# A change to a kernel

A Trainium2 kernel in raw Bass. Each change is traced through the code before it is run; then its result is given, and at the end why.

## The inputs

From the reference program:

~~~python
kernel_name = 'mk_dlrm_tower_d1_rec_r8_4e91fe'
~~~

The reference program's inputs, by name, type and shape:

~~~text
dense_ctx: float32 [512, 16]
ids: int32 [512, 39]
tbl_0: float32 [125000, 16]
tbl_1: float32 [1250, 16]
tbl_2: float32 [1000, 16]
tbl_3: float32 [1000, 16]
tbl_4: float32 [1250, 16]
tbl_5: float32 [12500, 16]
tbl_6: float32 [12500, 16]
tbl_7: float32 [1250, 16]
tbl_8: float32 [1000, 16]
tbl_9: float32 [1250, 16]
tbl_10: float32 [1000, 16]
tbl_11: float32 [1000, 16]
tbl_12: float32 [1000, 16]
tbl_13: float32 [12500, 16]
tbl_14: float32 [12500, 16]
tbl_15: float32 [1000, 16]
tbl_16: float32 [1000, 16]
tbl_17: float32 [1250, 16]
tbl_18: float32 [12500, 16]
tbl_19: float32 [125000, 16]
tbl_20: float32 [1250, 16]
tbl_21: float32 [1250, 16]
tbl_22: float32 [12500, 16]
tbl_23: float32 [12500, 16]
tbl_24: float32 [125000, 16]
tbl_25: float32 [1000, 16]
tbl_26: float32 [1000, 16]
tbl_27: float32 [1250, 16]
tbl_28: float32 [12500, 16]
tbl_29: float32 [125000, 16]
tbl_30: float32 [1250, 16]
tbl_31: float32 [1250, 16]
tbl_32: float32 [12500, 16]
tbl_33: float32 [125000, 16]
tbl_34: float32 [125000, 16]
tbl_35: float32 [12500, 16]
tbl_36: float32 [125000, 16]
tbl_37: float32 [125000, 16]
tbl_38: float32 [1000, 16]
W_top1: float32 [400, 512]
b_top1: float32 [512]
W_top2: float32 [512, 256]
b_top2: float32 [256]
W_top3: float32 [256, 1]
L0_rec_w0: float32 [1521, 128]
L0_rec_w1: float32 [4992, 128]
L0_rec_w2: float32 [4992, 128]
L0_rec_b0: float32 [128]
L0_rec_b1: float32 [128]
L0_rec_b2: float32 [128]
~~~

## The kernel

This version passes the check below. Parts that the changes do not touch are left out, as marked.

~~~python
from contextlib import ExitStack
import concourse.bass as bass
from concourse import mybir
ALU = mybir.AluOpType
ACT = mybir.ActivationFunctionType
F32 = mybir.dt.float32
I32 = mybir.dt.int32
AX_X = mybir.AxisListType.X
P = 128
BATCH = 512
FIELDS = 39
EMB = 16
UNITS = 128
LAYERS = 3
TILE_B = 32
TILES = BATCH // TILE_B
N = TILE_B * EMB
H = N // 2
GROUP = P // TILE_B
GROUPS = -(-FIELDS // GROUP)
LAST_GROUP = FIELDS - GROUP * (GROUPS - 1)
# ... lines 22 to 38 stand in the diff
    return out
CHUNKS = chunks()
NCH = len(CHUNKS)
XB_ROW = [sum(n for _, _, n in CHUNKS[:c]) for c in range(NCH + 1)]
FIRST_P = PLAIN_IN.index(0)
LAST_P = NCH - 1 - PLAIN_IN[::-1].index(0)
NP = PAIRS // 2
STEPS = 2 * NCH
RING = 14
RING_AT = [0, 3, 6, 10, 0, 3, 7, 11, 0, 4, 8, 11, 0, 3, 7, 11, 0, 4, 8, 0, 4, 10]
def ring_back(s):
    n = CHUNKS[s % NCH][2]
    for d in range(1, STEPS + 1):
        r = (s - d) % STEPS
        if RING_AT[r] < RING_AT[s] + n and RING_AT[s] < RING_AT[r] + CHUNKS[r % NCH][2]:
# ... lines 54 to 63 stand in the diff
def build(nc, ids_in, base_in, masks_in, table, xt, xq, dense_t, w0a, w0b, w1, w2, b0, b1, b2,
          wt1, bt1, wt2, bt2, wt3, out):
    ctx = ExitStack()
    with ctx:
        def sb(name, shape, dt=F32):
            return ctx.enter_context(nc.sbuf_tensor(name, shape, dt))
        def pb(name):
            return ctx.enter_context(nc.psum_tensor(name, [P, N], F32))
        def sem(name):
            return ctx.enter_context(nc.semaphore(name))
# ... lines 74 to 80 stand in the diff
        x3 = sb("x3", [WIDE, N])
        xr = sb("xr", [WIDE, STEPS0, N])
        xb = sb("xb", [P, FIELDS, N])
        z = sb("z", [P, RING, N])
        sums = sb("sums", [P, SUM_SLOTS, 3, 2, H])
        w0_sb = sb("w0_sb", [WIDE, STEPS0, UNITS])
        w_sb = [None, sb("w1_sb", [P, FIELDS, UNITS]), sb("w2_sb", [P, FIELDS, UNITS])]
        s_sb = [None, sb("s1_sb", [P, 3, PAIRS, UNITS // 2]), sb("s2_sb", [P, 3, PAIRS, UNITS // 2])]
        bias = sb("bias", [P, LAYERS])
        ones = sb("ones", [P, UNITS // 2])
        traw0 = sb("traw0", [P, N])
        raw12 = sb("raw12", [P, N])
        sq = sb("sq", [P, 2, N])
        v = sb("v", [P, N])
        cross = sb("cross", [P, N])
        ssum = sb("ssum", [P, LAYERS, TILE_B])
        inv = sb("inv", [P, LAYERS, TILE_B])
        rnorm = sb("rnorm", [P, LAYERS, TILE_B])
        feat = sb("feat", [P, TILES + LAYERS - 1, LAYERS, TILE_B])
        bt1_sb = sb("bt1_sb", [P, TOP1 // P])
        bt2_sb = sb("bt2_sb", [P, TOP2 // P])
        wt3_sb = sb("wt3_sb", [P, TOP2 // P])
# ... lines 103 to 109 stand in the diff
        acc0 = pb("acc0")
        acc = [None, pb("acc1"), pb("acc2")]
        mix_ps = pb("mix_ps")
        p7_ps = pb("p7_ps")
        t_ps = [pb("t0_ps"), pb("t1_ps")]
        nrm_ps = pb("nrm_ps")
# ... lines 116 to 125 stand in the diff
        w_loaded = [None, sem("w1_loaded"), sem("w2_loaded")]
        bias_loaded, small_loaded = sem("bias_loaded"), sem("small_loaded")
        w0_ready = sem("w0_ready")
        s_step = [None, sem("s1_step"), sem("s2_step")]
        ones_ready, pads_ready = sem("ones_ready"), sem("pads_ready")
        x3_loaded, x3_copied = sem("x3_loaded"), sem("x3_copied")
        xr_loaded = [sem(f"xr_loaded{g}") for g in range(len(LOADS0))]
        xb_loaded = [sem(f"xb_loaded{c}") for c in range(NCH)]
        z0_ready = sem("z0_ready")
        z_ready, z_used = sem("z_ready"), sem("z_used")
        sums_ready = sem("sums_ready")
        acc0_ready = sem("acc0_ready")
        cross_ready, p1_ready, u2_ready = sem("cross_ready"), sem("p1_ready"), sem("u2_ready")
        v_step, v_used = sem("v_step"), sem("v_used")
        scaled_ready = sem("scaled_ready")
        t1_ready, t0_ready = sem("t1_ready"), sem("t0_ready")
# ... lines 142 to 147 stand in the diff
        h1_acc, h1_ready = sem("h1_acc"), sem("h1_ready")
        h2_acc, h2_ready = sem("h2_acc"), sem("h2_ready")
        y_acc, y_ready, y_written = sem("y_acc"), sem("y_ready"), sem("y_written")
        def at_first(i):
            return isinstance(i, int) and i == 0
        def chunks_to(i, k, c):
            return STEPS * i + (k - 1) * NCH + c + 1
        def mix_no(i, k):
# ... lines 156 to 166 stand in the diff
                        pool.wait_ge(xt_written, 64 * i)
                        pool.wait_ge(mixed_ready, i)
                    nc.gpsimd.tensor_tensor(rows_of[:, :], ids_sb[:, bass.ts(i, GROUPS)], base_sb[:, :],
                                            ALU.add).then_inc(rows_ready, 1)
                    pool.wait_ge(rows_ready, i + 1)
                    pool.sem_inc(rows_seen, 1)
                for g in groups:
# ... lines 174 to 188 stand in the diff
                                        ALU.add).then_inc(mixed_ready, 1)
            def pair_sums(i, k, c):
                p = CHUNKS[c][1]
                at = RING_AT[(k - 1) * NCH + c]
                n = (k - 1) * NP + p
                b11, t3 = z[:, at:at + 2, N1], z[:, at:at + 2, N2]
                b2 = z[:, at + 2:at + 4, :].rearrange("p r (h n) -> p h r n", h=2)
                t2, t41 = sums[:, n % SUM_SLOTS, 0, :, :], sums[:, n % SUM_SLOTS, 1:3, :, :]
                pool.wait_ge(z_ready, chunks_to(i, k, c))
                before = [(kk, cc) for kk in (1, 2) for cc in range(NCH) if CHUNKS[cc][0] == "P"]
# ... lines 199 to 201 left out
                elif not at_first(i):
                    pool.wait_ge(z_used, chunks_to(i - 1, kk, cc))
                done = 2 * (2 * NP * i + n)
                nc.gpsimd.tensor_tensor(t2, t3, b11, ALU.add).then_inc(sums_ready, 1)
                pool.wait_ge(sums_ready, done + 1)
                t2_twice = t2.rearrange("p (a r) n -> p a r n", a=1).broadcast_to([P, 2, 2, H])
                nc.gpsimd.tensor_tensor(t41, b2, t2_twice, ALU.subtract).then_inc(sums_ready, 1)
            def tile(i, mix=True, gathers=True, last=False):
                for k in (1, 2):
                    for c in range(NCH):
# ... lines 212 to 218 left out
                        if k == 2 and c == LAST_P and gathers:
                            gather(i + 2, range(5, GROUPS))
                        if k == 2 and c == FIRST_P + 1 and last:
                            nc.gpsimd.memset(xb[:, 3:5, :], 0.0).then_inc(pads_ready, 1)
            gather(0, range(GROUPS))
            mix_rows(0)
            gather(1, range(GROUPS))
            tile(0)
            with pool.Fori(1, TILES - 2) as i:
                tile(i)
            tile(TILES - 2, gathers=False)
            tile(TILES - 1, mix=False, gathers=False, last=True)
        @block.sync
# ... lines 232 to 268 stand in the diff
                             bass.AP(src.tensor, src.offset, [[0, P], [1, rows * N]])).then_inc(xb_loaded[c], 16)
            def load_chunk(i, c):
                t, d, rows = CHUNKS[c]
                plain = xt[bass.ds(i, 1), :, :].rearrange("a m n -> (a m) n")
                mix = xq[bass.ds(i, 1), :, :].rearrange("a m n -> (a m) n")
                if t == "D":
                    load_rows(c, plain, d, rows, XB_ROW[c])
                else:
                    load_rows(c, mix, 2 * d, 2, XB_ROW[c])
                    load_rows(c, plain, pair_fields(d)[0][1], 2, XB_ROW[c] + 2)
# ... lines 279 to 285 stand in the diff
            sp.dma_start(w_sb[2][:, :, :], w2.rearrange("(m h) o -> h m o", h=P)).then_inc(w_loaded[2], 16)
            write_rows(1)
            write_mixed(1)
            sp.wait_ge(xt_written, 128)
            sp.wait_ge(acc0_ready, 1)
            load_layer0(1)
            def load_fields(i):
                sp.wait_ge(xq_written, 16 * (i + 1))
                for c in range(NCH):
                    sp.wait_ge(z_ready, chunks_to(i - 1, 2, c))
                    load_chunk(i, c)
            with sp.Fori(1, TILES - 1) as i:
# ... lines 298 to 300 left out
                sp.wait_ge(xt_written, 64 * (i + 2))
                sp.wait_ge(acc0_ready, i + 1)
                load_layer0(i + 1)
            load_fields(TILES - 1)
            sp.wait_ge(z_ready, chunks_to(TILES - 1, 2, 0))
            sp.dma_start(wt1_sb, wt1[0:LAYERS * P, :].rearrange("(k p) o -> p k o", p=P)
                         ).then_inc(small_loaded, 16)
# ... lines 308 to 315 stand in the diff
        @block.scalar
        def _(act):
            for k, b in enumerate((b0, b1, b2)):
                act.dma_start(bias[:, k:k + 1], b.rearrange("(p a) -> p a", a=1)).then_inc(bias_loaded, 16)
            act.wait_ge(ones_ready, 1)
# ... lines 321 to 329 stand in the diff
                          allow_slow_non_contiguous=True).then_inc(small_loaded, 16)
            act.dma_start(wt3_sb[:, :], wt3.rearrange("(k p) a -> p (k a)", p=P),
                          allow_slow_non_contiguous=True).then_inc(small_loaded, 16)
            def evacuate0(i):
                act.wait_ge(acc0_ready, i + 1)
                if not at_first(i):
                    act.wait_ge(t0_ready, i)
                    act.wait_ge(feat_ready, i)
                nc.scalar.activation(sq[:, 0, :], acc0[:, :], ACT.Square, bias=bias[:, 0:1]).then_inc(sq_ready[0], 1)
# ... lines 339 to 346 stand in the diff
                act.wait_ge(z_used, chunks_to(i, k, LAST_P))
                if not (at_first(i) and k == 1):
                    act.wait_ge(v_step, 5 * n)
                    act.wait_ge(v_used, n)
                nc.scalar.copy(cross[RIGHT, N2], mix_ps[LEFT, N2]).then_inc(cross_ready, 1)
                nc.scalar.copy(p7_ps[RIGHT, N2], mix_ps[LEFT, N1]).then_inc(cross_ready, 1)
                act.wait_ge(v_step, 5 * n + 2)
                nc.scalar.copy(cross[LEFT, N1], cross[RIGHT, N2]).then_inc(u2_ready, 1)
                nc.scalar.copy(v[LEFT, N1], mix_ps[RIGHT, N1]).then_inc(p1_ready, 1)
            def evacuate1(i, last=False):
                act.wait_ge(v_used, mix_no(i, 1) + 1)
                if not last:
                    act.wait_ge(z0_ready, len(LOADS0) * (i + 2))
                nc.scalar.copy(t_ps[1][:, :], raw12[:, :]).then_inc(t1_ready, 1)
                if not at_first(i):
                    act.wait_ge(ssum_ready[2], i)
                nc.scalar.activation(sq[:, 1, :], raw12[:, :], ACT.Square).then_inc(sq_ready[1], 1)
            def evacuate2(i):
                act.wait_ge(scaled_ready, i + 1)
                act.wait_ge(ssum_ready[1], i + 1)
                nc.scalar.activation(sq[:, 1, :], raw12[:, :], ACT.Square, bias=bias[:, 2:3]).then_inc(sq_ready[2], 1)
                nc.scalar.activation(raw12[:, :], raw12[:, :], ACT.Identity,
                                     bias=bias[:, 2:3]).then_inc(raw_ready[2], 1)
            def square_root(event, k0, k1):
                act.wait_ge(nrm_ready, event + 1)
                nc.scalar.activation(root[:, k0:k1, :], nrm[:, k0:k1, :], ACT.Sqrt).then_inc(root_ready, 1)
            def tile(i, first=False, last=False):
                if not first:
# ... lines 375 to 382 left out
                square_root(i + 1, *layers_of(first, last))
            evacuate0(0)
            square_root(0, 0, 1)
            tile(0, first=True)
            with act.Fori(1, TILES - 1) as i:
                tile(i)
            tile(TILES - 1, last=True)
# ... lines 390 to 396 stand in the diff
                                     bias=bt1_sb[:, j:j + 1]).then_inc(h1_ready, 1)
            for j in range(TOP2 // P):
                act.wait_ge(h2_acc, j + 1)
                nc.scalar.activation(h2[:, j, :], t_ps[j][:, :], ACT.Relu,
                                     bias=bt2_sb[:, j:j + 1]).then_inc(h2_ready, 1)
            act.wait_ge(y_acc, 1)
            nc.scalar.copy(y_sb, nrm_ps[0:1, :]).then_inc(y_ready, 1)
        @block.vector
        def _(dve):
            def over_d(x):
# ... lines 407 to 435 stand in the diff
                        xr[0:n, k0:k1, :], ALU.mult).then_inc(z0_ready, 1)
            def products(i, k, c):
                s = (k - 1) * NCH + c
                (kind, _, n), at = CHUNKS[c], RING_AT[s]
                if c == 0:
# ... lines 441 to 444 left out
                if back <= s:
                    dve.wait_ge(z_used, STEPS * i + s - back + 1)
                elif not at_first(i):
                    dve.wait_ge(z_used, STEPS * (i - 1) + s - back + 1 + STEPS)
                nc.vector.tensor_tensor(
                    z[:, at:at + n, :],
                    t_ps[k - 1][:, :].rearrange("p (a n) -> p a n", a=1).broadcast_to([P, n, N]),
                    xb[:, XB_ROW[c]:XB_ROW[c] + n, :], ALU.mult).then_inc(z_ready, 1)
            def shared_sums(i, k):
                n = mix_no(i, k)
                dve.wait_ge(cross_ready, 2 * n + 1)
                nc.vector.tensor_tensor(cross[RIGHT, N2], cross[RIGHT, N2], mix_ps[RIGHT, N1],
                                        ALU.add).then_inc(v_step, 1)
                dve.wait_ge(v_step, 5 * n + 1)
                nc.vector.tensor_tensor(cross[RIGHT, N2], cross[RIGHT, N2], mix_ps[RIGHT, N2],
                                        ALU.add).then_inc(v_step, 1)
                dve.wait_ge(v_step, 5 * n + 2)
                dve.wait_ge(cross_ready, 2 * n + 2)
                nc.vector.tensor_tensor(v[RIGHT, N1], cross[RIGHT, N2], p7_ps[RIGHT, N1], ALU.add).then_inc(v_step, 1)
                dve.wait_ge(v_step, 5 * n + 3)
                nc.vector.tensor_tensor(v[RIGHT, N2], v[RIGHT, N1], p7_ps[RIGHT, N2], ALU.add).then_inc(v_step, 1)
                dve.wait_ge(u2_ready, n + 1)
                nc.vector.tensor_tensor(v[LEFT, N2], cross[LEFT, N1], mix_ps[LEFT, N1], ALU.add).then_inc(v_step, 1)
            def add_shared(i, k):
                n = mix_no(i, k)
                dve.wait_ge(z_used, chunks_to(i, k, NCH - 1))
                dve.wait_ge(v_step, 5 * n + 5)
                dve.wait_ge(p1_ready, n + 1)
                if k == 1:
                    nc.vector.scalar_tensor_tensor(raw12[:, :], acc[1][:, :], bias[:, 1:2], v[:, :],
                                                   ALU.add, ALU.add).then_inc(v_used, 1)
                else:
                    nc.vector.tensor_tensor(acc[2][:, :], acc[2][:, :], v[:, :], ALU.add).then_inc(v_used, 1)
# ... lines 478 to 492 stand in the diff
                nc.vector.tensor_tensor(prod[:, k0:k1, :], nrm[:, k0:k1, :], inv[:, k0:k1, :],
                                        ALU.mult).then_inc(norm_step, 1)
                dve.wait_ge(norm_step, 4 * event + 2)
                nc.vector.scalar_tensor_tensor(half[:, k0:k1, :], prod[:, k0:k1, :], -0.5, inv[:, k0:k1, :],
                                               ALU.mult, ALU.mult).then_inc(norm_step, 1)
                dve.wait_ge(norm_step, 4 * event + 3)
                nc.vector.scalar_tensor_tensor(rnorm[:, k0:k1, :], half[:, k0:k1, :], 1.5, inv[:, k0:k1, :],
                                               ALU.add, ALU.mult).then_inc(norm_step, 1)
                dve.wait_ge(norm_step, 4 * event + 4)
                cols = feat[:, bass.ds(event, 1), :, :].rearrange("p a k b -> p (a k) b")
                nc.vector.tensor_tensor(cols[:, k0:k1, :], dsum[:, k0:k1, :], rnorm[:, k0:k1, :],
                                        ALU.mult).then_inc(feat_ready, 1)
            def scale0(i):
                nc.vector.scalar_tensor_tensor(by_sample(t_ps[0][:, :]), by_sample(acc0[:, :]), bias[:, 0:1],
                                               over_d(rnorm[:, 0, :]), ALU.add, ALU.mult).then_inc(t0_ready, 1)
            def tile(i, first=False, last=False):
                for c in range(NCH):
                    products(i, 1, c)
                    if c == 2 and not first:
                        shared_sums(i - 1, 2)
                    if c == 5 and not first:
# ... lines 514 to 525 stand in the diff
                    products(i, 2, c)
                    if c == 4:
                        norm_sums(1, i)
                    if c == 6 and not last:
                        norm_sums(0, i + 1)
                    if c == 10:
                        normalize(i + 1, *layers_of(first, last))
                        if not last:
# ... lines 534 to 547 stand in the diff
                tile(i)
# ... lines 549 to 556 stand in the diff
                if not at_first(i):
                    pe.wait_ge(raw_ready[0], i)
                    pe.wait_ge(t0_ready, i)
                for g, (k0, k1) in enumerate(LOADS0):
                    pe.wait_ge(z0_ready, len(LOADS0) * i + g + 1)
                    for k in range(k0, k1):
                        n = WIDE if k < STEPS0 - 1 else NARROW
                        for o in (LEFT, RIGHT):
                            last = nc.tensor.matmul(acc0[o, :], w0_sb[0:n, k, o], xr[0:n, k, :],
                                                    start=(k == 0), stop=(k == STEPS0 - 1))
                last.then_inc(acc0_ready, 1)
            def direct(i, k, c):
                _, field, n = CHUNKS[c]
                at = RING_AT[(k - 1) * NCH + c]
                for r in range(n):
                    for o in (LEFT, RIGHT):
                        last = nc.tensor.matmul(acc[k][o, :], w_sb[k][:, field + r, o], z[:, at + r, :],
                                                start=(c == 0 and r == 0), stop=(c == NCH - 1 and r == n - 1),
                                                skip_group_check=True)
                last.then_inc(z_used, 1)
            def pairs(i, k, c):
                p = CHUNKS[c][1]
                at = RING_AT[(k - 1) * NCH + c]
                n = (k - 1) * NP + p
                slot = n % SUM_SLOTS
                first, final = c == FIRST_P, c == LAST_P
# ... lines 583 to 585 left out
                for r, (a, b) in enumerate(pair_fields(p)):
                    s4 = s_sb[k][:, 2, 2 * p + r, :]
                    block(acc[k], LEFT, N1, w_sb[k][:, b, LEFT], z[:, at + 2 + r, N1])
                    block(mix_ps, RIGHT, N1, w_sb[k][:, a, LEFT], z[:, at + r, N1], first and r == 0, final and r == 1)
                    block(acc[k], LEFT, N2, s4, z[:, at + 2 + r, N2])
                    block(p7_ps, RIGHT, N1, w_sb[k][:, a, RIGHT], z[:, at + r, N2], first and r == 0, final and r == 1)
                done = 2 * (2 * NP * i + n)
                pe.wait_ge(sums_ready, done + 1)
                block(mix_ps, LEFT, N2, s_sb[k][:, 1, 2 * p, :], sums[:, slot, 0, 0, :], first, final)
                block(mix_ps, RIGHT, N2, s_sb[k][:, 1, 2 * p + 1, :], sums[:, slot, 0, 1, :], False, final)
                pe.wait_ge(sums_ready, done + 2)
                for r, (a, b) in enumerate(pair_fields(p)):
                    block(mix_ps, LEFT, N1, s_sb[k][:, 0, 2 * p + r, :], sums[:, slot, 2, r, :], False, final and r == 1)
                    last = block(acc[k], RIGHT, N1, w_sb[k][:, b, RIGHT], sums[:, slot, 1, r, :])
                last.then_inc(z_used, 1)
            def layer(i, k, chunks, first=False):
                for c in chunks:
                    if c == 0 and not at_first(i):
                        if k == 1:
                            pe.wait_ge(v_used, mix_no(i - 1, 1) + 1)
# ... lines 606 to 612 stand in the diff
                    pe.wait_ge(z_ready, chunks_to(i, k, c))
                    if CHUNKS[c][0] == "D":
                        direct(i, k, c)
                    else:
                        pairs(i, k, c)
            def add_partitions(event, k0, k1):
                for k in range(k0, k1):
                    pe.wait_ge(ssum_ready[k], event - k + 1)
                if not at_first(event):
                    pe.wait_ge(feat_ready, event)
                for o in (LEFT, RIGHT):
                    last = nc.tensor.matmul(nrm_ps[o, k0 * TILE_B:k1 * TILE_B], ones[:, :],
                                            ssum[:, k0:k1, :].rearrange("p k b -> p (k b)"),
                                            start=True, stop=True)
                last.then_inc(nrm_ready, 1)
            def tile(i, first=False, last=False):
                layer(i, 1, range(NCH), first)
                if not last:
                    layer0(i + 1)
# ... lines 632 to 638 stand in the diff
            tile(0, first=True)
# ... lines 640 to 646 stand in the diff
            for j in range(TOP1 // P):
                o = slice(j * P, (j + 1) * P)
                if j == 2:
                    pe.wait_ge(v_step, 5 * mix_no(TILES, 1))
                    pe.wait_ge(p1_ready, mix_no(TILES, 1))
                    add_partitions(TILES + 1, 2, 3)
# ... lines 653 to 659 stand in the diff
                nc.tensor.matmul(h1_ps[j][:, :], wt1_sb[:, LAYERS - 1, o], feat[:, LAYERS - 1:LAYERS - 1 + TILES, LAYERS - 1, :],
                                 start=False, stop=True).then_inc(h1_acc, 1)
            for k in range(TOP1 // P):
                pe.wait_ge(h1_ready, k + 1)
                for j in range(TOP2 // P):
                    last = nc.tensor.matmul(t_ps[j][:, :], wt2_sb[:, k, j * P:(j + 1) * P], h1[:, k, :],
                                            start=(k == 0), stop=(k == TOP1 // P - 1))
                    if k == TOP1 // P - 1:
# ... lines 668 to 673 left out
def kernel(**inputs):
    import numpy as np
# ... lines 676 to 678 left out
    a = {name: np.ascontiguousarray(v) for name, v in inputs.items()}
    tables = [a[f"tbl_{f}"] for f in range(FIELDS)]
    vocab = [t.shape[0] for t in tables]
    starts = np.concatenate([[0], np.cumsum(vocab)])[:FIELDS]
    ids = np.zeros((BATCH, GROUPS * GROUP), np.int32)
    ids[:, :FIELDS] = a["ids"]
    ids = ids.reshape(TILES, TILE_B, GROUPS, GROUP).transpose(3, 1, 0, 2).reshape(P, TILES * GROUPS)
    base = np.zeros(GROUPS * GROUP, np.int32)
    base[:FIELDS] = starts
    base = np.repeat(base.reshape(GROUPS, GROUP).T, TILE_B, axis=0)
    w0 = a["L0_rec_w0"].reshape(FIELDS, FIELDS, UNITS)
    w0a, w0b = (np.zeros((WIDE, STEPS0, UNITS), np.float32) for _ in range(2))
    h = np.arange(FIELDS)
# ... lines 692 to 701 stand in the diff
        "w1": a["L0_rec_w1"], "w2": a["L0_rec_w2"], "b0": a["L0_rec_b0"], "b1": a["L0_rec_b1"],
        "b2": a["L0_rec_b2"], "wt1": a["W_top1"], "bt1": a["b_top1"], "wt2": a["W_top2"], "bt2": a["b_top2"],
        "wt3": a["W_top3"],
    }
    nc = bacc.Bacc("TRN2", target_bir_lowering=False, num_devices=1, dynamic_dma_scratch_size=4096)
    t = {n: nc.dram_tensor(f"in_{n}", v.shape, mb.dt.from_np(v.dtype), kind="ExternalInput").ap()
         for n, v in ins.items()}
    xt = nc.dram_tensor("xt", [TILES, XT_ROWS, N], mb.dt.float32, kind="Internal").ap()
    xq = nc.dram_tensor("xq", [TILES, PAIRS, N], mb.dt.float32, kind="Internal").ap()
    out = nc.dram_tensor("out_y", [BATCH, 1], mb.dt.float32, kind="ExternalOutput").ap()
    build(nc, t["ids"], t["base"], t["masks"], t["table"], xt, xq, t["dense_t"], t["w0a"], t["w0b"], t["w1"], t["w2"],
          t["b0"], t["b1"], t["b2"], t["wt1"], t["bt1"], t["wt2"], t["bt2"], t["wt3"], out)
    r = run(nc, [{f"in_{n}": v for n, v in ins.items()}], core_ids=[0])
    return r.results[0]["out_y"]
~~~

## The check

Each version is built for the chip and then run in the instruction-level simulator with its race detector on. The run must end, and the outputs must be finite and agree with the reference within bounds. A version can fail by a data race, a semaphore race, a deadlock, NaN or inf, wrong values, a read of memory that it has not written, or a refusal by the build. The simulator fills memory that was never written with NaN and refuses most reads of bytes that still belong to an earlier tile.

## Change 1, to the kernel above

~~~diff
--- before.py
+++ after.py
@@ -22,17 +22,16 @@
 SHIFTS = FIELDS // 2 + 1
 PER_STEP = 3
 STEPS0 = -(-SHIFTS // PER_STEP)
-SHIFT_OF = [[PER_STEP * k + j + 1 for j in range(PER_STEP)] for k in range(STEPS0 - 1)] + [[SHIFTS - 1, 0]]
+SHIFT_OF = [[k + STEPS0 * j for j in range(PER_STEP) if k + STEPS0 * j < SHIFTS] for k in range(STEPS0)]
 WIDE = PER_STEP * FIELDS
-NARROW = 2 * FIELDS
+NARROW = len(SHIFT_OF[-1]) * FIELDS
 XT_ROWS = FIELDS + SHIFTS - 1
 LOADS0 = [(0, 2), (2, 4), (4, 6), (6, 7)]
 PAIR_GROUPS = 3
-PAIRED = 2 * GROUP * PAIR_GROUPS
-PAIRS = PAIRED // 2
+PAIRS = GROUP * PAIR_GROUPS
 PLAIN_IN = [3, 3, 0, 0, 3, 0, 0, 3, 0, 0, 3]
 def chunks():
-    out, field, p = [], PAIRED, 0
+    out, field, p = [], 2 * PAIRS, 0
     for n in PLAIN_IN:
         out.append(("D", field, n) if n else ("P", p, 4))
         field, p = field + n, p + (not n)
@@ -54,10 +53,12 @@
             return d
 RING_BACK = [ring_back(s) for s in range(STEPS)]
 SUM_SLOTS = 2
+QUADS = [q for q in ((0, PAIRS // GROUP, GROUP), (PAIRS // GROUP, 1, PAIRS % GROUP)) if q[2]]
 LEFT, RIGHT = slice(0, UNITS // 2), slice(UNITS // 2, UNITS)
 N1, N2 = slice(0, H), slice(H, N)
 TOP1, TOP2 = 512, 256
 DENSE = 16
+DENSE_AT = 32
 def pair_fields(p):
     q, j = p // 2, 2 * (p % 2)
     return [(2 * GROUP * q + j + r, 2 * GROUP * q + GROUP + j + r) for r in range(2)]
@@ -74,7 +75,7 @@
         ids_sb = sb("ids_sb", [P, TILES * GROUPS], I32)
         base_sb = sb("base_sb", [P, GROUPS], I32)
         rows_of = sb("rows_of", [P, GROUPS], I32)
-        masks = sb("masks", [P, 2, PAIR_GROUPS, EMB])
+        masks = sb("masks", [P, 2])
         gathered = sb("gathered", [P, GROUPS, EMB])
         masked = sb("masked", [P, PAIR_GROUPS, EMB])
         mixed = sb("mixed", [P, PAIR_GROUPS, EMB])
@@ -103,7 +104,7 @@
         warm = sb("warm", [P, 1])
         w0m = z[0:WIDE, 0:2, :].rearrange("p a n -> p (a n)")[:, 0:STEPS0 * UNITS].rearrange(
             "p (k o) -> p k o", k=STEPS0)
-        wt1_sb, wt1d_sb, dense_sb = xb[:, 0:3, :], xb[:, 3, :], xb[:, 4, :]
+        wt1_sb, wt1d_sb, dense_sb = xb[:, 0:3, :], xb[:, 3, 0:P], xb[:, 4, :]
         wt2_sb = xb[:, 5:7, :].rearrange("p a n -> p (a n)").rearrange("p (k o) -> p k o", o=TOP2)
         h1, h2 = z[:, 0:4, :], z[:, 4:6, :]
         y_sb = traw0[0:1, :]
@@ -116,10 +117,11 @@
         nrm, root, prod, half, dsum = (
             nrm_ps[:, r * LAYERS * TILE_B:(r + 1) * LAYERS * TILE_B].rearrange("p (k b) -> p k b", k=LAYERS)
             for r in range(5))
+        dsum_alone = t_ps[1][:, 0:LAYERS * TILE_B].rearrange("p (k b) -> p k b", k=LAYERS)
         h1_ps = [acc0, acc[1], mix_ps, p7_ps]
-        ids_loaded = sem("ids_loaded")
+        ids_loaded, masks_loaded = sem("ids_loaded"), sem("masks_loaded")
         rows_ready, rows_seen = sem("rows_ready"), sem("rows_seen")
-        rows_gathered = sem("rows_gathered")
+        rows_gathered, last_gathered = sem("rows_gathered"), sem("last_gathered")
         mixed_step, mixed_ready = sem("mixed_step"), sem("mixed_ready")
         xt_written, xq_written = sem("xt_written"), sem("xq_written")
         w0a_loaded, w0b_loaded = sem("w0a_loaded"), sem("w0b_loaded")
@@ -142,6 +144,7 @@
         sq_ready = [sem(f"sq_ready{k}") for k in range(LAYERS)]
         raw_ready = [sem("raw_ready0"), None, sem("raw_ready2")]
         ssum_ready = [sem(f"ssum_ready{k}") for k in range(LAYERS)]
+        dsum_ready = sem("dsum_ready")
         nrm_ready, root_ready = sem("nrm_ready"), sem("root_ready")
         norm_step = sem("norm_step")
         feat_ready = sem("feat_ready")
@@ -156,11 +159,22 @@
             return 2 * i + k - 1
         def layers_of(first=False, last=False):
             return (1 if last else 0), (2 if first else 3)
+        def load_x(engine, i):
+            blk = xt[bass.ds(i, 1), :, :].rearrange("a m n -> (a m) n")
+            src = bass.AP(blk.tensor, blk.offset, [[0, PER_STEP], [N, FIELDS], [1, N]])
+            engine.dma_start(x3[:, :], src).then_inc(x3_loaded, 16)
+        def load_shifted(engine, i, g):
+            k0, k1 = LOADS0[g]
+            shifts = len(SHIFT_OF[k1 - 1])
+            blk = xt[bass.ds(i, 1), :, :].rearrange("a m n -> (a m) n")
+            src = bass.AP(blk.tensor, blk.offset + k0 * N, [[STEPS0 * N, shifts], [N, FIELDS], [1, (k1 - k0) * N]])
+            engine.dma_start(xr[0:shifts * FIELDS, k0:k1, :].rearrange("p k n -> p (k n)"),
+                             src).then_inc(xr_loaded[g], 16)
         block = ctx.enter_context(nc.Block())
         @block.gpsimd
         def _(pool):
             nc.gpsimd.memset(ones[:, :], 1.0).then_inc(ones_ready, 1)
-            pool.wait_ge(ids_loaded, 48)
+            pool.wait_ge(ids_loaded, 32)
             def gather(i, groups):
                 if groups[0] == 0:
                     if not at_first(i):
@@ -174,15 +188,20 @@
                     n = P if g < GROUPS - 1 else LAST_GROUP * TILE_B
                     nc.gpsimd.indirect_dma_start(
                         gathered[0:n, g, :], None, table[:, :],
-                        bass.IndirectOffsetOnAxis(rows_of[0:n, g:g + 1], 0)).then_inc(rows_gathered, 16)
+                        bass.IndirectOffsetOnAxis(rows_of[0:n, g:g + 1], 0)
+                        ).then_inc(rows_gathered if g < GROUPS - 1 else last_gathered, 16)
+            def over_row(x):
+                return x.rearrange("p (a b) -> p a b", a=1).broadcast_to([P, PAIR_GROUPS, EMB])
             def mix_rows(i):
                 both = gathered[:, 0:2 * PAIR_GROUPS, :].rearrange("p (q s) d -> p q s d", s=2)
-                pool.wait_ge(rows_gathered, 16 * GROUPS * (i + 1))
-                if not at_first(i):
+                pool.wait_ge(rows_gathered, 16 * (GROUPS - 1) * (i + 1))
+                if at_first(i):
+                    pool.wait_ge(masks_loaded, 16)
+                else:
                     pool.wait_ge(xq_written, 16 * i)
-                nc.gpsimd.tensor_tensor(masked[:, :, :], both[:, :, 1, :], masks[:, 1, :, :],
+                nc.gpsimd.tensor_tensor(masked[:, :, :], both[:, :, 1, :], over_row(masks[:, 1:2]),
                                         ALU.mult).then_inc(mixed_step, 1)
-                nc.gpsimd.tensor_tensor(mixed[:, :, :], both[:, :, 0, :], masks[:, 0, :, :],
+                nc.gpsimd.tensor_tensor(mixed[:, :, :], both[:, :, 0, :], over_row(masks[:, 0:1]),
                                         ALU.mult).then_inc(mixed_step, 1)
                 pool.wait_ge(mixed_step, 2 * i + 2)
                 nc.gpsimd.tensor_tensor(mixed[:, :, :], mixed[:, :, :], masked[:, :, :],
@@ -232,37 +251,31 @@
         def _(sp):
             sp.dma_start(ids_sb[:, :], ids_in).then_inc(ids_loaded, 16)
             sp.dma_start(base_sb[:, :], base_in).then_inc(ids_loaded, 16)
-            sp.dma_start(masks[:, :, :, :], masks_in).then_inc(ids_loaded, 16)
+            sp.dma_start(masks[:, :], masks_in).then_inc(masks_loaded, 16)
             sp.dma_start(w0m, w0b).then_inc(w0b_loaded, 16)
             sp.dma_start(w0_sb[:, :, :], w0a).then_inc(w0a_loaded, 16)
             sp.dma_start(w_sb[1][:, :, :], w1.rearrange("(m h) o -> h m o", h=P)).then_inc(w_loaded[1], 16)
             def write_rows(i):
-                sp.wait_ge(rows_gathered, 16 * GROUPS * (i + 1))
-                for first, rows in ((0, FIELDS), (FIELDS, SHIFTS - 1)):
-                    full, rest = divmod(rows, GROUP)
-                    blk = xt[bass.ds(i, 1), first:first + rows, :].rearrange("a m n -> (a m) n")
-                    sp.dma_start(blk[0:full * GROUP, :].rearrange("(g f) (b d) -> (f b) g d", f=GROUP, d=EMB),
-                                 gathered[:, 0:full, :]).then_inc(xt_written, 16)
-                    sp.dma_start(blk[full * GROUP:rows, :].rearrange("f (b d) -> (f b) d", d=EMB),
-                                 gathered[0:rest * TILE_B, full, :]).then_inc(xt_written, 16)
+                def write(first, g0, g1, fields=GROUP):
+                    blk = xt[bass.ds(i, 1), first:first + (g1 - g0 - 1) * GROUP + fields, :].rearrange(
+                        "a (g f) (b d) -> (a f b) g d", f=fields, d=EMB)
+                    sp.dma_start(blk, gathered[0:fields * TILE_B, g0:g1, :]).then_inc(xt_written, 16)
+                full, rest = divmod(SHIFTS - 1, GROUP)
+                sp.wait_ge(rows_gathered, 16 * (GROUPS - 1) * (i + 1))
+                write(0, 0, GROUPS - 1)
+                write(FIELDS, 0, full)
+                write(FIELDS + full * GROUP, full, full + 1, rest)
+                sp.wait_ge(last_gathered, 16 * (i + 1))
+                write((GROUPS - 1) * GROUP, GROUPS - 1, GROUPS, LAST_GROUP)
             def write_mixed(i):
                 sp.wait_ge(mixed_ready, i + 1)
                 blk = xq[bass.ds(i, 1), :, :].rearrange("a m n -> (a m) n")
                 sp.dma_start(blk.rearrange("(q f) (b d) -> (f b) q d", f=GROUP, d=EMB),
                              mixed[:, :, :]).then_inc(xq_written, 16)
-            def load_layer0(i, with_x3=True):
-                blk = xt[bass.ds(i, 1), :, :].rearrange("a m n -> (a m) n")
-                if with_x3:
-                    for j in range(PER_STEP):
-                        sp.dma_start(x3[j * FIELDS:(j + 1) * FIELDS, :], blk[0:FIELDS, :]).then_inc(x3_loaded, 16)
-                for g, (k0, k1) in enumerate(LOADS0[:-1]):
-                    for j in range(PER_STEP):
-                        src = bass.AP(blk.tensor, blk.offset + (PER_STEP * k0 + j + 1) * N,
-                                      [[N, FIELDS], [PER_STEP * N, k1 - k0], [1, N]])
-                        sp.dma_start(xr[j * FIELDS:(j + 1) * FIELDS, k0:k1, :], src).then_inc(xr_loaded[g], 16)
-                for j, s in enumerate(SHIFT_OF[-1]):
-                    sp.dma_start(xr[j * FIELDS:(j + 1) * FIELDS, STEPS0 - 1, :],
-                                 blk[s:s + FIELDS, :]).then_inc(xr_loaded[-1], 16)
+            def load_layer0(i):
+                load_x(sp, i)
+                for g in range(len(LOADS0)):
+                    load_shifted(sp, i, g)
             def load_rows(c, blk, first, rows, at):
                 src = blk[first:first + rows, :].rearrange("m n -> (m n)")
                 sp.dma_start(xb[:, at:at + rows, :].rearrange("p m n -> p (m n)"),
@@ -279,7 +292,8 @@
             write_rows(0)
             write_mixed(0)
             sp.wait_ge(xt_written, 64)
-            load_layer0(0, with_x3=False)
+            load_shifted(sp, 0, 0)
+            load_shifted(sp, 0, 2)
             sp.wait_ge(xq_written, 16)
             for c in range(NCH):
                 load_chunk(0, c)
@@ -308,8 +322,11 @@
             sp.wait_ge(z_ready, chunks_to(TILES - 1, 2, 2))
             sp.dma_start(wt2_sb, wt2.rearrange("(k p) o -> p k o", p=P)).then_inc(small_loaded, 16)
             sp.wait_ge(pads_ready, 1)
-            sp.dma_start(wt1d_sb[0:DENSE, :], wt1[LAYERS * P:LAYERS * P + DENSE, :]).then_inc(small_loaded, 16)
-            sp.dma_start(dense_sb[0:DENSE, :], dense_t).then_inc(small_loaded, 16)
+            for j in range(TOP1 // P):
+                r = slice(j * DENSE_AT, j * DENSE_AT + DENSE)
+                sp.dma_start(wt1d_sb[r, :], wt1[LAYERS * P:LAYERS * P + DENSE, j * P:(j + 1) * P]
+                             ).then_inc(small_loaded, 16)
+                sp.dma_start(dense_sb[r, :], dense_t).then_inc(small_loaded, 16)
             sp.wait_ge(y_ready, 1)
             sp.dma_start(out.rearrange("b a -> a b"), y_sb).then_inc(y_written, 16)
             sp.wait_ge(y_written, 16)
@@ -321,9 +338,9 @@
             nc.scalar.activation(warm[:, :], ones[:, 0:1], ACT.Sqrt)
             act.wait_ge(bias_loaded, 48)
             act.wait_ge(xt_written, 64)
-            for j in range(PER_STEP):
-                act.dma_start(x3[j * FIELDS:(j + 1) * FIELDS, :],
-                              xt[0, 0:FIELDS, :]).then_inc(x3_loaded, 16)
+            load_x(act, 0)
+            load_shifted(act, 0, 1)
+            load_shifted(act, 0, 3)
             act.dma_start(bt1_sb[:, :], bt1.rearrange("(k p) -> p k", p=P),
                           allow_slow_non_contiguous=True).then_inc(small_loaded, 16)
             act.dma_start(bt2_sb[:, :], bt2.rearrange("(k p) -> p k", p=P),
@@ -339,8 +356,11 @@
                 nc.scalar.activation(traw0[:, :], acc0[:, :], ACT.Identity,
                                      bias=bias[:, 0:1]).then_inc(raw_ready[0], 1)
             def copy_x(i):
-                act.wait_ge(x3_loaded, 16 * PER_STEP * (i + 1))
-                act.wait_ge(z_ready, STEPS * (i - 1))
+                act.wait_ge(x3_loaded, 16 * (i + 1))
+                if isinstance(i, int) and i == 1:
+                    act.wait_ge(feat_ready, 1)
+                else:
+                    act.wait_ge(z_ready, STEPS * (i - 1))
                 nc.scalar.copy(t_ps[1][0:WIDE, :], x3[:, :]).then_inc(x3_copied, 1)
             def carry(i, k):
                 n = mix_no(i, k)
@@ -390,7 +410,7 @@
             carry(TILES - 1, 2)
             evacuate2(TILES - 1)
             square_root(TILES + 1, 2, 3)
-            act.wait_ge(small_loaded, 7 * 16)
+            act.wait_ge(small_loaded, 13 * 16)
             for j in range(TOP1 // P):
                 act.wait_ge(h1_acc, j + 1)
                 nc.scalar.activation(h1[:, j, :], h1_ps[j][:, :], ACT.Relu,
@@ -407,29 +427,32 @@
                 return x.rearrange("p (b a) -> p b a", a=1).broadcast_to([P, TILE_B, EMB])
             def by_sample(x):
                 return x.rearrange("p (b d) -> p b d", d=EMB)
-            def mixed_weights(k):
-                pairs = w_sb[k][:, 0:PAIRED, :].rearrange("p (q s j) o -> p q s j o", s=2, j=GROUP)
-                a11, a21 = pairs[:, :, 0, :, LEFT], pairs[:, :, 0, :, RIGHT]
-                a12, a22 = pairs[:, :, 1, :, LEFT], pairs[:, :, 1, :, RIGHT]
-                s1, s2, s4 = (s_sb[k][:, r, :, :].rearrange("p (q j) o -> p q j o", j=GROUP) for r in range(3))
-                dve.wait_ge(w_loaded[k], 16)
-                nc.vector.tensor_tensor(s1, a21, a22, ALU.add).then_inc(s_step[k], 1)
-                dve.wait_ge(s_step[k], 1)
-                nc.vector.tensor_tensor(s2, s1, a11, ALU.subtract).then_inc(s_step[k], 1)
-                dve.wait_ge(s_step[k], 2)
-                nc.vector.tensor_tensor(s4, a12, s2, ALU.subtract).then_inc(s_step[k], 1)
-                nc.vector.tensor_tensor(a21, a11, a21, ALU.subtract).then_inc(s_step[k], 1)
+            def mixed_weights(k, part):
+                for q, groups, count in QUADS:
+                    rows = w_sb[k][:, 2 * GROUP * q:2 * GROUP * (q + groups), :].rearrange(
+                        "p (q s j) o -> p q s j o", s=2, j=GROUP)
+                    a11, a21 = rows[:, :, 0, 0:count, LEFT], rows[:, :, 0, 0:count, RIGHT]
+                    a12, a22 = rows[:, :, 1, 0:count, LEFT], rows[:, :, 1, 0:count, RIGHT]
+                    mine = slice(GROUP * q, GROUP * q + groups * count)
+                    s1, s2, s4 = (s_sb[k][:, r, mine, :].rearrange("p (q j) o -> p q j o", j=count) for r in range(3))
+                    if part:
+                        dve.wait_ge(s_step[k], part * len(QUADS))
+                    else:
+                        dve.wait_ge(w_loaded[k], 16)
+                    out_, x, y, op = [(s1, a21, a22, ALU.add), (s2, s1, a11, ALU.subtract),
+                                      (s4, a12, s2, ALU.subtract), (a21, a11, a21, ALU.subtract)][part]
+                    nc.vector.tensor_tensor(out_, x, y, op).then_inc(s_step[k], 1)
             def products0(i, groups):
                 if at_first(i):
-                    dve.wait_ge(x3_loaded, 16 * PER_STEP)
+                    dve.wait_ge(x3_loaded, 16)
                     x = x3[:, :]
                 else:
                     dve.wait_ge(x3_copied, i)
                     x = t_ps[1][0:WIDE, :]
                 for g in groups:
                     k0, k1 = LOADS0[g]
-                    loads, n = (PER_STEP, WIDE) if k1 < STEPS0 else (2, NARROW)
-                    dve.wait_ge(xr_loaded[g], 16 * loads * (i + 1))
+                    n = WIDE if k1 < STEPS0 else NARROW
+                    dve.wait_ge(xr_loaded[g], 16 * (i + 1))
                     nc.vector.tensor_tensor(
                         xr[0:n, k0:k1, :],
                         x[0:n, :].rearrange("p (a n) -> p a n", a=1).broadcast_to([n, k1 - k0, N]),
@@ -478,15 +501,23 @@
                     dve.wait_ge(v_used, n + 1)
                     nc.vector.tensor_tensor(by_sample(raw12[:, :]), by_sample(acc[2][:, :]),
                                             over_d(rnorm[:, 1, :]), ALU.mult).then_inc(scaled_ready, 1)
-            def norm_sums(k, i):
-                raw = traw0 if k == 0 else raw12
+            def sum_squares(k, i):
                 dve.wait_ge(sq_ready[k], i + 1)
+                nc.vector.tensor_reduce(ssum[:, k, :], by_sample(sq[:, min(k, 1), :]),
+                                        axis=AX_X, op=ALU.add).then_inc(ssum_ready[k], 1)
+            def sum_d(k, i, into=dsum):
                 if k != 1:
                     dve.wait_ge(raw_ready[k], i + 1)
-                nc.vector.tensor_reduce(dsum[:, k, :], by_sample(raw[:, :]), axis=AX_X, op=ALU.add)
-                nc.vector.tensor_reduce(ssum[:, k, :], by_sample(sq[:, min(k, 1), :]),
-                                        axis=AX_X, op=ALU.add).then_inc(ssum_ready[k], 1)
-            def normalize(event, k0, k1):
+                nc.vector.tensor_reduce(into[:, k, :], by_sample((traw0 if k == 0 else raw12)[:, :]),
+                                        axis=AX_X, op=ALU.add).then_inc(dsum_ready, 1)
+            def norm_sums(k, i):
+                sum_d(k, i)
+                sum_squares(k, i)
+            def normalize(event, k0, k1, dsum=dsum):
+                if k0 == 0:
+                    dve.wait_ge(dsum_ready, 1 if at_first(event) else 3 * event)
+                else:
+                    dve.wait_ge(dsum_ready, LAYERS * TILES - (2 - k0))
                 dve.wait_ge(root_ready, event + 1)
                 nc.vector.reciprocal(inv[:, k0:k1, :], root[:, k0:k1, :]).then_inc(norm_step, 1)
                 dve.wait_ge(norm_step, 4 * event + 1)
@@ -514,12 +545,12 @@
                         add_shared(i - 1, 2)
                     if c == 6 and not first:
                         norm_sums(2, i - 1)
-                    if c == 6 and first:
-                        mixed_weights(2)
+                    if c >= NCH - 4 and first:
+                        mixed_weights(2, c - NCH + 4)
                     if c == 8 and not last:
                         products0(i + 1, (0,))
                     if c == 10 and not last:
-                        products0(i + 1, (1, 2, 3))
+                        products0(i + 1, (1, 2, 3,))
                 shared_sums(i, 1)
                 add_shared(i, 1)
                 for c in range(NCH):
@@ -534,14 +565,13 @@
                             scale0(i + 1)
             dve.wait_ge(w0a_loaded, 16)
             dve.wait_ge(w0b_loaded, 16)
-            nc.vector.tensor_tensor(w0_sb[:, 0:STEPS0 - 1, :], w0_sb[:, 0:STEPS0 - 1, :],
-                                    w0m[:, 0:STEPS0 - 1, :], ALU.add).then_inc(w0_ready, 1)
-            nc.vector.tensor_tensor(w0_sb[0:FIELDS, STEPS0 - 1, :], w0_sb[0:FIELDS, STEPS0 - 1, :],
-                                    w0m[0:FIELDS, STEPS0 - 1, :], ALU.add).then_inc(w0_ready, 1)
-            mixed_weights(1)
+            nc.vector.tensor_tensor(w0_sb[:, :, :], w0_sb[:, :, :], w0m, ALU.add).then_inc(w0_ready, 1)
+            for part in range(4):
+                mixed_weights(1, part)
             products0(0, range(len(LOADS0)))
-            norm_sums(0, 0)
-            normalize(0, 0, 1)
+            sum_squares(0, 0)
+            sum_d(0, 0, dsum_alone)
+            normalize(0, 0, 1, dsum_alone)
             scale0(0)
             tile(0, first=True)
             with dve.Fori(1, TILES - 1) as i:
@@ -549,8 +579,9 @@
             tile(TILES - 1, last=True)
             shared_sums(TILES - 1, 2)
             add_shared(TILES - 1, 2)
-            norm_sums(2, TILES - 1)
-            normalize(TILES + 1, 2, 3)
+            sum_squares(2, TILES - 1)
+            sum_d(2, TILES - 1, dsum_alone)
+            normalize(TILES + 1, 2, 3, dsum_alone)
         @block.tensor
         def _(pe):
             def layer0(i):
@@ -606,7 +637,7 @@
                         else:
                             pe.wait_ge(scaled_ready, i)
                     if first and c == 0:
-                        pe.wait_ge(s_step[k], 4)
+                        pe.wait_ge(s_step[k], 4 * len(QUADS))
                     if c == FIRST_P and not (at_first(i) and k == 1):
                         pe.wait_ge(v_step, 5 * mix_no(i, k))
                         pe.wait_ge(p1_ready, mix_no(i, k))
@@ -632,7 +663,7 @@
                 layer(i, 2, range(0, 7), first)
                 add_partitions(i + 1, *layers_of(first, last))
                 layer(i, 2, range(7, NCH), first)
-            pe.wait_ge(w0_ready, 2)
+            pe.wait_ge(w0_ready, 1)
             pe.wait_ge(ones_ready, 1)
             layer0(0)
             add_partitions(0, 0, 1)
@@ -640,7 +671,7 @@
             with pe.Fori(1, TILES - 1) as i:
                 tile(i)
             tile(TILES - 1, last=True)
-            pe.wait_ge(small_loaded, 7 * 16)
+            pe.wait_ge(small_loaded, 13 * 16)
             pe.wait_ge(feat_ready, TILES + 1)
             pe.wait_ge(raw_ready[0], TILES)
             pe.wait_ge(v_used, mix_no(TILES - 1, 1) + 1)
@@ -653,7 +684,9 @@
                 for k in range(LAYERS - 1):
                     nc.tensor.matmul(h1_ps[j][:, :], wt1_sb[:, k, o], feat[:, k:k + TILES, k, :],
                                      start=(k == 0), stop=False)
-                nc.tensor.matmul(h1_ps[j][:, :], wt1d_sb[:, o], dense_sb[:, :], start=False, stop=False)
+            for j in range(TOP1 // P):
+                r = slice(j * DENSE_AT, (j + 1) * DENSE_AT)
+                nc.tensor.matmul(h1_ps[j][:, :], wt1d_sb[r, :], dense_sb[r, :], start=False, stop=False)
             pe.wait_ge(feat_ready, TILES + 2)
             for j in range(TOP1 // P):
                 o = slice(j * P, (j + 1) * P)
@@ -692,10 +725,10 @@
     for k, shifts in enumerate(SHIFT_OF):
         for j, s in enumerate(shifts):
             w0a[j * FIELDS:(j + 1) * FIELDS, k] = w0[h, (h + s) % FIELDS]
-            w0b[j * FIELDS:(j + 1) * FIELDS, k] = w0[(h + s) % FIELDS, h]
+            if s:
+                w0b[j * FIELDS:(j + 1) * FIELDS, k] = w0[(h + s) % FIELDS, h]
     second = (np.arange(P) % TILE_B >= TILE_B // 2).astype(np.float32)
-    masks = np.stack([1.0 - 2.0 * second, second], axis=1)[:, :, None, None]
-    masks = np.broadcast_to(masks, (P, 2, PAIR_GROUPS, EMB)).astype(np.float32)
+    masks = np.stack([1.0 - 2.0 * second, second], axis=1).astype(np.float32)
     ins = {
         "ids": np.ascontiguousarray(ids), "base": np.ascontiguousarray(base), "masks": np.ascontiguousarray(masks), "table": np.concatenate(tables),
         "dense_t": np.ascontiguousarray(a["dense_ctx"].T), "w0a": w0a, "w0b": w0b,
~~~

### Trace

1. Hunks in order.
- Constants: `SHIFT_OF`, `NARROW`, `PAIRS`, `QUADS`, `DENSE_AT`.
- Tensors: `masks` becomes [P, 2]; `wt1d_sb` becomes `xb[:, 3, 0:P]`; `dsum_alone` is a view of `t_ps[1]`.
- Semaphores: `masks_loaded`, `last_gathered`, `dsum_ready` are new.
- `load_x`, `load_shifted`: one DMA each into `x3` or `xr`.
- Pool: `ids_loaded` 32, split gather semaphore, broadcast masks.
- SP: `write_rows` with four writes, shorter `load_layer0`, first loads shared with ACT, eight dense loads.
- ACT: loads groups 1 and 3, `copy_x(1)` waits on `feat_ready`, `small_loaded` 13*16.
- DVE: `mixed_weights` in four parts, one w0 add, `sum_squares`/`sum_d`, waits in `normalize`.
- PE: `s_step`, `w0_ready`, dense matmuls on 32-row slices.
- Host: `w0b` skips shift 0, small masks.

2. Shifts. SHIFTS = 20 and STEPS0 = 7. The new lists are [0,7,14], [1,8,15], ... [5,12,19], [6,13], so each shift 0..19 appears once. NARROW = 78. `if s:` keeps the diagonal from being added twice, and shifts 1..19 over 39 fields name every unordered pair once. Host weights use the same `SHIFT_OF`, so weights and rows agree.

3. `load_shifted`. For g = 0 the source is `[[7N,3],[N,39],[1,2N]]` at offset 0: partition 39j+h receives rows 7j+h and 7j+h+1, which are steps 0 and 1. For g = 2 the last row is 4+14+38+1 = 57, inside XT_ROWS = 58. For g = 3 there are 2 shifts, 78 partitions and one row each, with last row 6+7+38 = 51. The matmul and product of step 6 use 0:78, so nothing unwritten is read.

4. Is the DMA legal with a [3, 39, 1024] source and a [117, 1024] destination? Element totals and walking order agree, and the SBUF side steps partitions only in dim 0, as the Trainium skill's SBUF page requires. The overlapping or step-0 side is a source; the DMA page permits a repeated source. Whether the builder insists on equal ranks is not stated. This remains a build risk, not a finding. With so few outer elements the DMA merely uses fewer engines.

5. `write_rows`. divmod(19, 4) = (4, 3). Writes cover rows 0..35 from groups 0..8, rows 39..54 from groups 0..3, rows 55..57 from group 4 partitions 0:96, and rows 36..38 from group 9 partitions 0:96. Together that is 58 rows, each once. Four increments of 16 keep 64 per tile. The rearrangement `(a f b)` has a of size 1, and f stride 512 = 32*16, so it merges.

6. Split gather semaphore. Nine gathers give 144 per tile, matching `16 * (GROUPS - 1) * (i + 1)`; the tenth gives `last_gathered` 16. Could gather(1) fill the count for tile 0? It waits `xt_written` 64, which needs the fourth write of tile 0 and hence `last_gathered` 16. The same wait protects `rows_of` and `gathered[:, 9]`. `mix_rows` reads groups 0..5 only, all under `rows_gathered`. Closed.

7. Masks. [P, 1] becomes [P, 1, 1] and broadcasts to [P, 3, 16], in SBUF on GpSimd. `mix_rows(0)` waits `masks_loaded` 16. `ids_loaded` now has two DMAs = 32. Closed.

8. x3 and xr counts. Tile 0: ACT issues `load_x` and groups 1 and 3 after `xt_written` 64, SP issues groups 0 and 2; each semaphore reaches 16. `products0(0)` waits 16 on each. SP's `load_layer0(1)` follows `acc0_ready` 1, which follows every `z0_ready` of tile 0, so overwriting x3 after DVE's direct read is ordered. For later i, `acc0_ready` i+1 implies `x3_copied` i was met. Middle trip i = 7: `16 * (7 + 1)` matches eight loads.

9. w0. `w0m` is [117, 7, 128] = 896 of 1024 columns, all loaded; `w0_sb` is loaded over its full shape. One increment matches `pe.wait_ge(w0_ready, 1)`. w0m sits in z, whose first later writer is DVE's own `products`, after DVE's wait for `s_step[1]` 1, which a DVE instruction behind this read raises.

10. `mixed_weights`. PAIRS = 12 gives QUADS = [(0, 3, 4)], length 1. Parts wait w_loaded, 1, 2, 3 and increment to 4; PE waits 4. Part 3 overwrites a21 after part 0 read it. For k = 2 the parts fall at c = 7, 8, 9, 10 of tile 0's first layer, before any `products(0, 2, c)`. Does PE need s_step[2] earlier? Only at `layer(0, 2)`, c = 0. The w2 load stands behind waits in SP's order, but none of them needs DVE or PE, so no cycle.

11. `dsum_ready`. Event 0: 1. Tile 0 adds k = 1 and k = 0: 3 = 3*1. Tile i adds three: 3(i+1) = 3*event. After tile 14 the count is 45; tile 15 adds two, 47 = 48-1. Final: 48 = 48-0. All increments come from DVE before its own wait, so no hang.

12. `dsum_alone` in `t_ps[1]`. Start: DVE writes columns 0:32 while PE may write `nrm_ps`, a different bank. The next user of `t_ps[1]` is ACT `copy_x(1)`. Could it collide with DVE's write or final read? It waits `feat_ready` 1, raised by the last multiply of `normalize(0, ...)`. Deadlock? That multiply needs `root_ready` 1, and ACT runs `square_root(0, 0, 1)` before `tile(0)`. End: k = 2 uses columns 64:96. ACT's last write there precedes `t1_ready` and DVE's products; PE's h2 writes need `h1_ready`, after `feat_ready` 18. No overlap.

13. Reversed order at the two ends: `sum_squares` first releases PE's add while `sum_d` runs. Inputs traw0 and raw12 have waits `raw_ready[k]`; evacuate0(1) overwrites traw0 only after `feat_ready` 1. In loop trips `norm_sums` keeps the old order, so dsum in `nrm_ps` is written before `ssum_ready`.

14. Dense. Pool zeroes `xb[:, 3:5, :]` and SP waits `pads_ready`; loads fill 32j..32j+15 for j = 0..3, rest zero. `small_loaded`: wt1, wt2, eight dense, bt1, bt2, wt3 = 13. Each matmul is K = 32, M = 128, at rows 32j, into its own bank `h1_ps[j]`. The collision rule for row tiles concerns one bank; the four are distinct, and the neighbours writing the same bank use all 128 rows. That leaves a full-row matmul on `h1_ps[3]` shortly ahead of the row-32 tiles, with no pair of small row tiles in one bank. Start partition 96 is permitted by the Trainium skill's TensorE page (0/32/64/96); whether the builder derives that position by itself is not printed.

15. Weighing. No count, order or shape was found wrong. The riskiest new access is `sum_d(..., dsum_alone)` in `t_ps[1]`, closed by `act.wait_ge(feat_ready, 1)`. The residual risk is a build refusal of the DMA shapes or the operand starting at partition 96. The forecast is a pass.

Verdict before the run: it passes the check (chance of passing: 77 in 100).

### Result

The version passed the check.

## Why change 1 passed

A near version failed with a data race:

~~~text
PsumBankConflict: PSUM bank conflict (core 0): PE WRITE(nrm_ps) and the earlier DVE WRITE(nrm_ps) both use PSUM bank 7, partitions 0-31, and nothing orders them: the earlier instruction is DVE instruction #11 and engine PE is only synchronized with DVE instructions through #10.
Prior Instruction I-1075 : DVE TensorReduce wait:S[raw_ready0]>=1 out=[dt.float32@nrm_ps_set+384:[[512, 128], [1, 32]]] in=[dt.float32@traw0_set:[[512, 128], [16, 32], [1, 16]]] op=AluOpType.add axis=AxisListType.X  update:S[dsum_ready0]++1
[cut]
~~~

From that version to this one (the hunks that bear on the fault; one other is left out):

~~~diff
--- before.py
+++ after.py
@@ -118,4 +118,5 @@
             nrm_ps[:, r * LAYERS * TILE_B:(r + 1) * LAYERS * TILE_B].rearrange("p (k b) -> p k b", k=LAYERS)
             for r in range(5))
+        dsum_alone = t_ps[1][:, 0:LAYERS * TILE_B].rearrange("p (k b) -> p k b", k=LAYERS)
         h1_ps = [acc0, acc[1], mix_ps, p7_ps]
         ids_loaded, masks_loaded = sem("ids_loaded"), sem("masks_loaded")
@@ -357,5 +358,8 @@
             def copy_x(i):
                 act.wait_ge(x3_loaded, 16 * (i + 1))
-                act.wait_ge(z_ready, STEPS * (i - 1))
+                if isinstance(i, int) and i == 1:
+                    act.wait_ge(feat_ready, 1)
+                else:
+                    act.wait_ge(z_ready, STEPS * (i - 1))
                 nc.scalar.copy(t_ps[1][0:WIDE, :], x3[:, :]).then_inc(x3_copied, 1)
             def carry(i, k):
@@ -498,16 +502,21 @@
                     nc.vector.tensor_tensor(by_sample(raw12[:, :]), by_sample(acc[2][:, :]),
                                             over_d(rnorm[:, 1, :]), ALU.mult).then_inc(scaled_ready, 1)
-            def norm_sums(k, i):
-                raw = traw0 if k == 0 else raw12
+            def sum_squares(k, i):
                 dve.wait_ge(sq_ready[k], i + 1)
                 nc.vector.tensor_reduce(ssum[:, k, :], by_sample(sq[:, min(k, 1), :]),
                                         axis=AX_X, op=ALU.add).then_inc(ssum_ready[k], 1)
+            def sum_d(k, i, into=dsum):
                 if k != 1:
                     dve.wait_ge(raw_ready[k], i + 1)
-                nc.vector.tensor_reduce(dsum[:, k, :], by_sample(raw[:, :]), axis=AX_X,
-                                        op=ALU.add).then_inc(dsum_ready[k], 1)
-            def normalize(event, k0, k1):
-                for k in range(k0, k1):
-                    dve.wait_ge(dsum_ready[k], event - k + 1)
+                nc.vector.tensor_reduce(into[:, k, :], by_sample((traw0 if k == 0 else raw12)[:, :]),
+                                        axis=AX_X, op=ALU.add).then_inc(dsum_ready, 1)
+            def norm_sums(k, i):
+                sum_d(k, i)
+                sum_squares(k, i)
+            def normalize(event, k0, k1, dsum=dsum):
+                if k0 == 0:
+                    dve.wait_ge(dsum_ready, 1 if at_first(event) else 3 * event)
+                else:
+                    dve.wait_ge(dsum_ready, LAYERS * TILES - (2 - k0))
                 dve.wait_ge(root_ready, event + 1)
                 nc.vector.reciprocal(inv[:, k0:k1, :], root[:, k0:k1, :]).then_inc(norm_step, 1)
@@ -561,6 +570,7 @@
                 mixed_weights(1, part)
             products0(0, range(len(LOADS0)))
-            norm_sums(0, 0)
-            normalize(0, 0, 1)
+            sum_squares(0, 0)
+            sum_d(0, 0, dsum_alone)
+            normalize(0, 0, 1, dsum_alone)
             scale0(0)
             tile(0, first=True)
@@ -570,6 +580,7 @@
             shared_sums(TILES - 1, 2)
             add_shared(TILES - 1, 2)
-            norm_sums(2, TILES - 1)
-            normalize(TILES + 1, 2, 3)
+            sum_squares(2, TILES - 1)
+            sum_d(2, TILES - 1, dsum_alone)
+            normalize(TILES + 1, 2, 3, dsum_alone)
         @block.tensor
         def _(pe):
~~~

The delicate place is the first event. `add_partitions(0, 0, 1)` writes `nrm_ps` and waits for DVE only through `ssum_ready[0]`. In the near version `norm_sums` raised `ssum_ready[k]` and then reduced `dsum` into the same bank. The message names that pair: DVE #11, I-1075, waits `raw_ready0` >= 1 and writes at `nrm_ps` +384 (4 * 96, row 4, layer 0), while PE is synchronized only through #10. `dsum_ready` did not help, since only `normalize`, on DVE, waited for it.

Here the first and last events use `sum_d(..., dsum_alone)`, in the bank of `t_ps[1]`. Between them, `norm_sums` runs `sum_d` before `sum_squares`, so PE's wait on `ssum_ready[k]` also covers the `dsum` write. The old kernel had that order everywhere.

The borrowed bank needs its own guard. For `i` = 1 the old wait `z_ready` >= `STEPS * (i - 1)` is a wait for 0; `act.wait_ge(feat_ready, 1)` puts ACT's copy after DVE's last read of `dsum_alone`. At the end, h2 matmuls into `t_ps[1]` follow `h1_ready`, which follows `feat_ready` 18.

The deciding rule is the message's: two engines on one PSUM bank and partitions need an order. The Trainium skill's PSUM page says the same per bank and quadrant, whatever the columns.

The trace in hindsight. The forecast was right. Steps 12 and 13 decided it: the separate bank at both ends, `feat_ready` 1 before `copy_x(1)`, and the kept order in the loop. The recounts hold: `dsum_ready` 1, 3, 45, 47, 48; `small_loaded` 1 + 1 + 8 + 3 = 13; last loaded row 57. Step 12 takes `copy_x(1)` as the next use of `t_ps[1]` although ACT's tile order is left out; `evacuate1(0)` waits `z0_ready` 8, which needs `x3_copied` 1, and closes that. The pass settles for the builder the doubts of step 4 (source and destination ranks) and step 14 (operands starting at partition 96). On the chip both are not run.

To carry over. When a semaphore increment is moved ahead of another write by the same engine, check whether the waiting engine touches that write's PSUM bank. If the write moves to a borrowed bank instead, check that the bank's next user waits for the last read, and that this wait is not for 0 on the first trip.
